# A change to a kernel

A Trainium2 kernel in raw Bass. Each change is traced through the code before it is run; then its result is given, and at the end why.

## The kernel

This version passes the check below. Parts that the changes do not touch are left out, as marked.

~~~python
from contextlib import ExitStack
import concourse.bass as bass
from concourse import mybir
F32 = mybir.dt.float32
BF16 = mybir.dt.bfloat16
I32 = mybir.dt.int32
ALU = mybir.AluOpType
ACT = mybir.ActivationFunctionType
AX_X = mybir.AxisListType.X
P = 128
G = 4
ROW = G * P
# ... lines 13 to 17 left out
def ds(start, size):
    return bass.ds(start, size)
def wait(eng, sem, value):
    if not (isinstance(value, int) and value <= 0):
        eng.wait_ge(sem, value)
class Chain:
    def __init__(self, eng, sem, per, first=0):
        self.eng, self.sem, self.per, self.first = eng, sem, per, first
        self.base, self.n = first, 0
    def body(self, number):
        self.base, self.n = self.first + number * self.per, 0
    def step(self, ins):
        ins.then_inc(self.sem, 1)
        self.n += 1
    def wait(self, n=None):
        self.eng.wait_ge(self.sem, self.base + (self.n if n is None else n))
def gnn_program(nc, x, src, dst, edge_attr_2, edge_attr_32, node_vec1, node_vec1_n2,
                spline_w, root_w, att_w, bias, gine_eps, gine_w1, gine_b1, gine_w2, gine_b2, out):
    N, D = x.shape
    E = src.shape[0]
    K = 5
    LAST = gine_eps.shape[0] - 1
    assert P % D == 0 and spline_w.shape[0] == K * K
    B = P // D
    COLS = -(-N // P)
    NT = COLS * P
# ... lines 44 to 49 left out
    assert CHUNKS % 2 == 0 and 0 < TAIL < CH
    HALF = CHUNKS // 2
    STEPS = [list(range(0, CH, STEP)), list(range(0, TAIL, STEP))]
    NSTEP = CHUNKS * len(STEPS[0]) + len(STEPS[1])
    SLOT_USES = (HALF + 1, HALF)
    MAIN = E // P
    REST = E - MAIN * P
    TILES = -(-(MAIN + 1) // (2 * G)) * 2 * G
    NG = TILES // G
    assert TILES > MAIN + 1 - (REST == 0) and MAIN % G == 2
    TRASH = NT
    RT = NT + ROW
    SW = D + 3
    AW = D + 1
    def dram(name, rows, width):
        return nc.dram_tensor(name, (rows, width), F32).ap()
    state = [dram("state_even", RT, SW), dram("state_odd", RT, SW)]
    agg = [None, dram("agg_1", RT, AW), dram("agg_2", RT, D), dram("agg_3", RT, D)]
    xt = [x, dram("x_1", NT, D), dram("x_2", NT, D), dram("x_3", NT, D)]
    with ExitStack() as ctx:
        def sb(name, shape, dt=F32):
            return ctx.enter_context(nc.sbuf_tensor(name, shape, dt))
        def sem(name):
            return ctx.enter_context(nc.semaphore(name))
        def pair(name):
            return [sem(name + "_0"), sem(name + "_1")]
        xs = sb("xs", [P, COLS, D])
        src_row = sb("src_row", [P, TILES], I32)
        dst_row = sb("dst_row", [P, TILES], I32)
        src_key = sb("src_key", [P, TILES])
        dst_key = sb("dst_key", [P, TILES])
        src_rel = sb("src_rel", [P, TILES])
        dst_rel = sb("dst_rel", [P, TILES])
        dst_first = sb("dst_first", [P, TILES], I32)
        attr2 = sb("attr2", [P, TILES, 2])
        hat = [sb("hat0", [P, TILES, K]), sb("hat1", [P, TILES, K])]
        ident = sb("ident", [P, P])
        earlier = sb("earlier", [P, ROW])
        earlier_own = sb("earlier_own", [P, P], BF16)
# ... lines 89 to 95 left out
        w_a = sb("w_a", [P, K, D])
        w_b = sb("w_b", [D, K, D])
        w1 = sb("w1", [P, P])
        w2 = sb("w2", [P, P])
        b1 = sb("b1", [P, 1])
        b2 = sb("b2", [P, 1])
        eps1 = sb("eps1", [P, 1])
        one = sb("one", [P, 1])
        ln_eps = sb("ln_eps", [P, 1])
        cj = hat[0][:, :, :].rearrange("p t k -> p (t k)")[:, 0:COLS]
        deg = hat[0][:, :, :].rearrange("p t k -> p (t k)")[:, COLS:2 * COLS]
        ci = hat[1][:, :, :].rearrange("p t k -> p (t k)")[:, 0:COLS]
        xg = [sb(f"xg{k}", [P, G, D]) for k in range(2)]
        src_at = [sb(f"src_at{k}", [P, G], I32) for k in range(2)]
        dst_at = [sb(f"dst_at{k}", [P, G], I32) for k in range(2)]
        first_at = [sb(f"first_at{k}", [P, G], I32) for k in range(2)]
        key_at = [sb(f"key_at{k}", [P, G]) for k in range(2)]
        st = [sb(f"st{k}", [P, G, SW]) for k in range(2)]
        st_new = [sb(f"st_new{k}", [P, G, SW]) for k in range(2)]
        msg = [sb(f"msg{k}", [P, G, D]) for k in range(2)]
        val = [sb(f"val{k}", [P, G, AW]) for k in range(2)]
        tmax = [sb(f"tmax{k}", [P, 2, G]) for k in range(2)]
        expo = [sb(f"expo{k}", [P, 2, G]) for k in range(2)]
        count = [sb(f"count{k}", [P, G]) for k in range(2)]
# ... lines 120 to 126 stand in the diff
            if start is not None:
                at[0] = start
            n = 1
            for s in shape:
                n *= s
            v = arena[:, at[0]:at[0] + n]
            at[0] += n
            assert at[0] <= ARENA
            if len(shape) == 2:
                v = v.rearrange("p (a b) -> p a b", a=shape[0])
            if len(shape) == 3:
                v = v.rearrange("p (a b c) -> p a b c", a=shape[0], b=shape[1])
            return v
        same = [cut([G, ROW], 0), cut([G, ROW])]
        same16 = [cut([G * ROW // 2], k * G * ROW).bitcast(BF16).rearrange("p (a b) -> p a b", a=G) for k in range(2)]
        apart = cut([G * ROW // 2], 2 * G * ROW).bitcast(BF16).rearrange("p (a b) -> p a b", a=G)
        key_sb = cut([ROW])
        own = cut([G * P // 2]).bitcast(BF16).rearrange("p (a b) -> p a b", a=G)
        rest = cut([G, AW])
        parts = cut([G * PARTS * AW // 2]).bitcast(BF16).rearrange("p (a c w) -> p a c w", a=G, c=PARTS)
        products = cut([sum(range(1, G + 1)) * P])
        logits16 = products[:, 0:G * ROW // 2].bitcast(BF16).rearrange("p (a b) -> p a b", a=G)
        z = cut([G, K, D])
        ty = cut([G, K, D])
# ... lines 151 to 159 stand in the diff
        xT, hT, oT = ([cut([STEP * D]) for _ in range(2)] for _ in range(3))
        scratch = sb("scratch", [P, B, D])
        small = sb("small", [P, 2, 8, CH])
        psum = ctx.enter_context(nc.psum_tensor("psum", [P, 8, 512], F32))
        pool_consts = sem("pool_consts")
        cleared = sem("cleared")
        factors_cleared = sem("factors_cleared")
        pool_turns, sp_turns = sem("pool_turns"), sem("sp_turns")
        edges_in, consts_in, nodes_in, last_stored = sem("edges_in"), sem("consts_in"), sem("nodes_in"), sem("last_stored")
        setup, setup_steps = sem("setup"), sem("setup_steps")
        zeroed = sem("zeroed")
# ... lines 171 to 176 stand in the diff
        x_got, st_got = pair("x_got"), pair("st_got")
        z_ready, z_turned, z_turned_sb, y_ready = sem("z_ready"), sem("z_turned"), sem("z_turned_sb"), sem("y_ready")
        y_used, t_ready, t_row, max_ready = sem("y_used"), sem("t_ready"), sem("t_row"), sem("max_ready")
        key_row, apart_ready, same_ready = sem("key_row"), sem("apart_ready"), sem("same_ready")
        expo_in, expo_out, val_ready, sum_ready, st_ready = (sem("expo_in"), sem("expo_out"), sem("val_ready"),
                                                             sem("sum_ready"), sem("st_ready"))
        key_copied, own_ready, count_ready = sem("key_copied"), sem("own_ready"), sem("count_ready")
        first_ready = sem("first_ready")
        st_sent = pair("st_sent")
        ge = [None] + [sem(f"e{l}_steps") for l in (1, 2, 3)]
        g_rows_at, g_keys_at, g_firsts_at = sem("g_rows_at"), sem("g_keys_at"), sem("g_firsts_at")
        g_got, attr_in = pair("g_got"), pair("attr_in")
        g_key_row, g_same, g_sent_in, g_relu, g_sum, g_sum_sb = (sem("g_key_row"), sem("g_same"), sem("g_sent_in"),
                                                                 sem("g_relu"), sem("g_sum"), sem("g_sum_sb"))
        agg_sent = pair("agg_sent")
        n_steps = [sem(f"n{l}_steps") for l in range(4)]
        n_in = pair("n_in")
        n_expo_in, n_expo_out, n_share, n_scaled = sem("n_expo_in"), sem("n_expo_out"), sem("n_share"), sem("n_scaled")
        n_y, n_centred, n_squared, n_rstd, n_done = (sem("n_y"), sem("n_centred"), sem("n_squared"), sem("n_rstd"),
                                                     sem("n_done"))
        n_shared = sem("n_shared")
        n_var, n_std = sem("n_var"), sem("n_std")
        n_weighted = sem("n_weighted")
        m_h, m_turned, m_turned_sb, m_hid, m_hid_sb, m_out, m_out_sb, m_back, m_back_used = (
            sem("m_h"), sem("m_turned"), sem("m_turned_sb"), sem("m_hid"), sem("m_hid_sb"), sem("m_out"),
            sem("m_out_sb"), sem("m_back"), sem("m_back_used"))
# ... lines 203 to 214 left out
        def sizes(n, c):
            w = min(STEP, n - c) * D
            assert w % P == 0 or w < P
# ... lines 218 to 220 left out
        def chunks(eng, body):
            body(0, 0, CH)
            body(0, 1, CH)
            with eng.Fori(1, HALF - 1) as i:
# ... lines 225 to 238 left out
            return (i + 1, 0, TAIL if isinstance(i, int) and i == HALF - 1 else CH)
        def steps_at(i, s, n, lag):
            per = len(STEPS[0])
            for m in range(len(STEPS[n == TAIL])):
                number = (2 * i + s) * per + m - lag
                if isinstance(number, int) and number < 0:
                    yield None
                elif m >= lag:
                    yield number, (m - lag) % 2, STEPS[0][m - lag], n
                else:
                    yield number, (m - lag) % 2, STEPS[0][m - lag], CH
        def steps_left(lag):
            for m in range(len(STEPS[1]) - lag, len(STEPS[1])):
                number = CHUNKS * len(STEPS[0]) + m
                yield (number, m % 2, STEPS[1][m], TAIL) if m >= 0 else (number, m % 2, STEPS[0][m], CH)
        def groups(eng, body):
            body(0, 0)
            body(0, 1)
            with eng.Fori(1, NG // 2 - 2) as i:
                body(i, 0)
                body(i, 1)
            for i in (NG // 2 - 2, NG // 2 - 1):
                body(i, 0)
# ... lines 262 to 269 stand in the diff
        def after_states(eng):
            for k in range(2):
                eng.wait_ge(st_sent[k], 16 * G * (NG // 2))
        def after_nodes(eng, l):
            for s in range(2):
                eng.wait_ge(x_stored[s], 16 * SLOT_USES[s] * (l + 1))
        def after_edges(eng, l):
            for k in range(2):
                eng.wait_ge(agg_sent[k], 16 * G * (NG // 2) * l)
        def loaded(l, i, s):
            if l == 0:
                return 32 * (i + 1)
            return 32 * SLOT_USES[s] + 16 * ((l - 1) * SLOT_USES[s] + i + 1)
        def last_cols(i, s):
            return max(0, min(CH, LASTP - (2 * i + s) * CH)) if isinstance(i, int) else CH
        assert (2 * HALF - 2) * CH <= LASTP < CHUNKS * CH
        def x_loaded(i, s):
            if not isinstance(i, int):
                return 48 * (i + 1)
            return sum(48 if last_cols(m, s) else 32 for m in range(i + 1))
        def in_layer(l, i, s):
            return l * (CHUNKS + 1) + 2 * i + s
        def attr_loaded(i, k):
# ... lines 293 to 297 left out
        def _(sp):
# ... lines 299 to 303 left out
            sp.dma_start(attr2[:, 0:MAIN, :].rearrange("p t a -> p (t a)"),
                         edge_attr_2[0:MAIN * P, :].rearrange("(p t) a -> p (t a)", p=P)).then_inc(edges_in, 16)
            sp.dma_start(attr2[0:REST, MAIN, :], edge_attr_2[MAIN * P:E, :]).then_inc(edges_in, 16)
            def const(to, of):
                sp.dma_start(to, of).then_inc(consts_in, 16)
# ... lines 309 to 315 left out
            for i in range(K):
                to = w_a[i * D:(i + 1) * D, :, :] if i < B else w_b[:, :, :]
                const(to, spline_w.rearrange("(j i) f o -> i f j o", i=K)[i])
            const(att1[:, :], att_w[0:D].rearrange("(a o) -> a o", a=1).to_broadcast([P, D]))
            const(att2[:, :], att_w[D:2 * D].rearrange("(a o) -> a o", a=1).to_broadcast([P, D]))
            const(bias_b[:, :], bias.rearrange("(a o) -> a o", a=1).to_broadcast([P, D]))
            const(eps1[:, :], gine_eps[LAST:LAST + 1].rearrange("(a o) -> a o", a=1).to_broadcast([P, 1]))
            def load_x(i, s, n):
                wait(sp, turned, (2 * i + s - 1) * len(STEPS[0]))
                sp.sem_inc(sp_turns, 1)
# ... lines 326 to 328 left out
                sp.dma_start(to[0:HEAD, 0:n * D], x_head[:, ds(c, n * D)]).then_inc(x_in[s], 16)
                sp.dma_start(to[HEAD:P - 1, 0:n * D], x_mid[:, ds(c, n * D)]).then_inc(x_in[s], 16)
                have = last_cols(i, s)
                if have:
                    sp.dma_start(to[P - 1:P, 0:have * D], x_last[:, ds(c, have * D)]).then_inc(x_in[s], 16)
            def store_init(i, s, n):
                sp.wait_ge(rooted, 2 * i + s + 1)
                c = cols(i, s) * SW
                for t in range(2):
                    sp.dma_start(table(state[t], SW)[:, ds(c, n * SW)],
                                 node_in[s][0][:, 0:n, :].rearrange("p c w -> p (c w)")).then_inc(init_stored[s], 16)
                    if n == TAIL:
                        sp.dma_start(state[t][NT:RT, :].rearrange("(p c) w -> p (c w)", p=P),
# ... lines 342 to 347 left out
            with sp.Fori(1, HALF - 1) as i:
# ... lines 349 to 355 left out
            def load_attr(i, k):
# ... lines 357 to 363 left out
                sp.dma_start(attr[k][:, :, :].rearrange("p t w -> p (t w)"),
                             edge_attr_32[0:MAIN * P, :].rearrange("(p t) w -> p (t w)", p=P)[
                                 :, ds((2 * i + k) * (G * D), G * D)]).then_inc(attr_in[k], 16)
            def load_nodes(l):
                def body(i, s, n):
# ... lines 369 to 372 left out
                    if l == 0:
                        c = cols(i, s) * SW
                        for t in range(2):
                            sp.dma_start(node_in[s][t][:, 0:n, :].rearrange("p c w -> p (c w)"),
                                         table(state[t], SW)[:, ds(c, n * SW)]).then_inc(n_in[s], 16)
                    else:
                        w = AW if l == 1 else D
                        sp.dma_start(node_in[s][0].rearrange("p c w -> p (c w)")[:, 0:n * w],
                                     table(agg[l], w)[:, ds(cols(i, s) * w, n * w)]).then_inc(n_in[s], 16)
                return body
            def store_nodes(l, i, s, n):
                c = cols(i, s) * D
                if l == 2:
                    sp.wait_ge(n_weighted, 2 * i + s + 1)
                    sp.dma_start(table(xt[3], D)[:, ds(c, n * D)],
                                 node_in[s][1].rearrange("p c w -> p (c w)")[:, 0:n * D]).then_inc(x_stored[s], 16)
                    return
                sp.wait_ge(n_done, in_layer(l, i, s) + 1)
                if l < 3:
                    sp.dma_start(table(xt[l + 1], D)[:, ds(c, n * D)], xs_flat[:, ds(c, n * D)]).then_inc(x_stored[s], 16)
                else:
                    sp.dma_start(out_head[:, ds(c, n * D)], xs_flat[0:HEAD, ds(c, n * D)]).then_inc(out_stored[s], 16)
                    sp.dma_start(out_mid[:, ds(c, n * D)], xs_flat[HEAD:P - 1, ds(c, n * D)]).then_inc(out_stored[s], 16)
            def nodes(l):
                load = load_nodes(l)
                for i in range(2):
                    for s in range(2):
                        load(i, s, CH)
                with sp.Fori(2, HALF) as i:
                    for s in range(2):
                        load(i, s, CH)
                        store_nodes(l, i - 2, s, CH)
                load(HALF, 0, TAIL)
                for i in (HALF - 2, HALF - 1):
# ... lines 407 to 418 stand in the diff
            for v, to in ((node_vec1, cj), (node_vec1_n2, ci)):
                for a, b in ((0, HEAD), (HEAD, P - 1)):
                    sp.dma_start(to[a:b, :], v[a * COLS:b * COLS, :].rearrange("(p c) a -> p (c a)", p=b - a)).then_inc(nodes_in, 16)
                sp.dma_start(to[P - 1:P, 0:LASTP], v[(P - 1) * COLS:N, :].rearrange("(p c) a -> p (c a)", p=1)).then_inc(nodes_in, 16)
            groups(sp, load_attr)
            for l in (1, 2, 3):
                after_edges(sp, l)
                nodes(l)
            sp.dma_start(out_last, xs_flat[P - 1:P, 0:LASTP * D]).then_inc(last_stored, 16)
            for s in range(2):
                sp.wait_ge(out_stored[s], 32 * SLOT_USES[s])
            sp.wait_ge(last_stored, 16)
        @block.gpsimd
        def _(pool):
            nc.gpsimd.memset(ident[:, :], 0.0)
            nc.gpsimd.memset(earlier[:, :], 1.0).then_inc(pool_consts, 1)
            nc.gpsimd.iota(spare_i[:, :], [[P, G]], base=TRASH, channel_multiplier=1)
            pool.wait_ge(pool_consts, 1)
            nc.gpsimd.affine_select(out=ident[:, :], in_=ident[:, :], compare_op=ALU.not_equal, fill=1.0,
                                    base=0, pattern=[[-1, P]], channel_multiplier=1)
            nc.gpsimd.affine_select(out=earlier[:, ROW - P:ROW], in_=earlier[:, ROW - P:ROW], compare_op=ALU.is_gt,
                                    fill=0.0, base=0, pattern=[[-1, P]], channel_multiplier=1)
            nc.gpsimd.affine_select(out=key_sb[:, 0:P], in_=earlier[:, 0:P], compare_op=ALU.is_gt,
                                    fill=0.0, base=0, pattern=[[1, P]], channel_multiplier=-1).then_inc(pool_consts, 1)
            def gather(to, of, rows, done):
                pool.sem_inc(pool_turns, 1)
                for t in range(G):
                    nc.gpsimd.indirect_dma_start(to[:, t, :], None, of, bass.IndirectOffsetOnAxis(rows[:, t:t + 1], 0),
                                                 bounds_check=of.shape[0] - 1, oob_is_err=True).then_inc(done, 16)
            def scatter(to, rows, of, done, **add):
                pool.sem_inc(pool_turns, 1)
# ... lines 450 to 455 stand in the diff
                pool.wait_ge(st_ready, 2 * i + k + 1)
                pool.wait_ge(first_ready, 2 * i + k + 1)
                scatter(state[k], first_at[k], st_new[k], st_sent[k])
            def body0(i, k):
                pool.wait_ge(rows_at, 2 * i + k + 1)
                wait(pool, st_sent[k], 16 * G * i)
                gather(st[k], state[k], src_at[k], st_got[k])
                if not (isinstance(i, int) and 2 * i + k == 0):
                    send_states(i - 1 + k, 1 - k)
                for ahead in (2, 3) if isinstance(i, int) and 2 * i + k == 0 else (3,):
                    if not is_last(i, k, ahead):
                        pool.wait_ge(dst_rows_at, 2 * i + k + ahead + 1)
                        pool.wait_ge(z_ready, 2 * i + k + ahead - 1)
                        gather_x((k + ahead) % 2)
# ... lines 470 to 475 stand in the diff
            def nodes(l):
                def flat(t, n):
                    return t.rearrange("p c w -> p (c w)")[:, 0:n * D].rearrange("p (c w) -> p c w", w=D)
                def factor(f, n):
                    return f.unsqueeze(2).to_broadcast([P, n, D])
                def scale(i, s, n):
                    if l == 0:
                        pool.wait_ge(n_share, 2 * i + s + 1)
                        v, f = node_in[s][1][:, 0:n, 2:2 + D], small[:, s, 3, 0:n]
                    else:
                        pool.wait_ge(n_in[s], loaded(l, i, s))
                        v, f = flat(node_in[s][0], n), (deg if l == 2 else ci)[:, ds(cols(i, s), n)]
                    ins = nc.gpsimd.tensor_tensor(v, v, factor(f, n), ALU.mult)
                    if l == 0:
                        ins.then_inc(n_shared, 1)
                        pool.wait_ge(n_shared, 2 * i + s + 1)
                        pool.sem_inc(pool_turns, 1)
                        ins = nc.gpsimd.tensor_tensor(v, v, xs[:, ds(cols(i, s), n), :], ALU.add)
                    ins.then_inc(n_scaled, 1)
                def finish(i, s, n):
                    x_now = xs[:, ds(cols(i, s), n), :]
                    if l != 2:
                        pool.wait_ge(n_rstd, in_layer(l, i, s) + 1)
                        pool.sem_inc(pool_turns, 1)
                        nc.gpsimd.tensor_tensor(x_now, y[s][:, 0:n, :], factor(small[:, s, 7, 0:n], n),
                                                ALU.mult).then_inc(n_done, 1)
                    else:
                        pool.wait_ge(n_done, in_layer(l, i, s) + 1)
                        wait(pool, x_stored[s], 16 * (2 * SLOT_USES[s] + i))
                        nc.gpsimd.tensor_tensor(flat(node_in[s][1], n), x_now, factor(cj[:, ds(cols(i, s), n)], n),
                                                ALU.mult).then_inc(n_weighted, 1)
# ... lines 507 to 520 left out
            def edges(l):
                def get(i, k):
                    pool.wait_ge(g_rows_at, (l - 1) * NG + 2 * i + k + 1)
                    gather(xg[k], xt[l], src_at[k], g_got[k])
                def body(i, k):
                    g = (l - 1) * NG + 2 * i + k
                    pool.wait_ge(g_sum_sb, g + 1)
                    pool.wait_ge(g_firsts_at, g + 1)
                    wait(pool, agg_sent[1 - k], 16 * G * ((l - 1) * (NG // 2) + i + k))
                    scatter(agg[l], first_at[k], sums[k][:, :, 0:AW if l == 1 else D], agg_sent[k], compute_op=ALU.add)
# ... lines 531 to 545 left out
        def _(act):
# ... lines 547 to 554 left out
            def stage_dst(i, k):
                copy(dst_at[k][:, :], dst_row[:, ds((2 * i + k) * G, G)]).then_inc(dst_rows_at, 1)
            def stage_keys(i, k, key, done):
                copy(key_at[k][:, :], key[:, ds((2 * i + k) * G, G)]).then_inc(done, 1)
            def stage_src(i, k, done):
                copy(src_at[k][:, :], src_row[:, ds((2 * i + k) * G, G)]).then_inc(done, 1)
# ... lines 561 to 565 left out
            def turned0(i, k):
# ... lines 567 to 569 left out
                copy(zt_a, bank(2))
                copy(zt_b[0:D, :], psum[0:D, 3, :]).then_inc(z_turned_sb, 1)
            def key_row0(i, k):
# ... lines 573 to 575 left out
                copy(key_sb, bank(0)).then_inc(key_copied, 1)
# ... lines 577 to 584 left out
            def body0(i, k):
                g = 2 * i + k
                if not is_last(i, k, 3):
                    act.wait_ge(z_ready, g + 2)
# ... lines 589 to 605 left out
            act.wait_ge(z_ready, 1)
# ... lines 607 to 611 left out
            def nodes(l):
                def square(i, s, n):
# ... lines 614 to 616 left out
                    nc.scalar.activation(sq[s][:, 0:n, :], y[s][:, 0:n, :], ACT.Square, scale=D ** -0.5).then_inc(n_squared, 1)
# ... lines 618 to 672 left out
            def edges(l):
# ... lines 674 to 676 left out
                def body(i, k):
                    g = (l - 1) * NG + 2 * i + k
                    act.wait_ge(g_got[k], 16 * G * ((l - 1) * (NG // 2) + i + 1))
# ... lines 680 to 687 left out
                    wait(act, agg_sent[k], 16 * G * ((l - 1) * (NG // 2) + i))
                    if l > 1:
                        copy(first_at[k][:, :], dst_first[:, ds((2 * i + k) * G, G)]).then_inc(g_firsts_at, 1)
                    act.wait_ge(g_sum, g + 1)
                    w = AW if l == 1 else D
# ... lines 693 to 702 left out
        def _(pe):
# ... lines 704 to 730 left out
            def rows_of(to, column):
                for t in range(G):
                    last = nc.tensor.transpose(to[:, t * P:(t + 1) * P], column[:, t:t + 1].to_broadcast([P, P]),
# ... lines 734 to 740 left out
            def turn0(i, k):
                g = 2 * i + k
                pe.wait_ge(z_ready, g + 1)
# ... lines 744 to 749 left out
            def spline0(i, k):
# ... lines 751 to 753 left out
                for t in range(G):
                    o = psum[:, 4 + t // 2, t % 2 * K * D:(t % 2 + 1) * K * D]
                    nc.tensor.matmul(o, zt_a[:, t * P:(t + 1) * P], w_a[:, :, :].rearrange("p j o -> p (j o)"),
# ... lines 757 to 781 left out
            def sum0(i, k):
# ... lines 783 to 786 left out
                sum_shared(k, same16[k], lambda b: parts[:, b, :, :].rearrange("p c w -> p (c w)"),
                           PARTS * AW, sum_ready)
# ... lines 789 to 810 left out
            def edges(l):
                def prepare(i, k):
                    g = (l - 1) * NG + 2 * i + k
# ... lines 814 to 816 left out
                def body(i, k):
                    g = (l - 1) * NG + 2 * i + k
# ... lines 819 to 823 left out
                    else:
                        pe.wait_ge(g_got[k], 16 * G * ((l - 1) * (NG // 2) + i + 1))
                    wait(pe, g_sum_sb, g - 1)
                    of = val[k] if l == 1 else xg[k]
                    sum_shared(k, same[k], lambda b: of[:, b, :], AW if l == 1 else D, g_sum)
# ... lines 829 to 872 left out
                    while any(left):
                        for stage, steps in zip((hidden, result, turn_back), left):
                            if steps:
                                stage(*steps.pop(0))
        @block.vector
        def _(dve):
            v = nc.vector
            begin = Chain(dve, setup_steps, 0)
            def link(ins):
                begin.step(ins)
                begin.wait()
            v.memset(src_row[:, MAIN:TILES], -1)
            v.memset(dst_row[:, MAIN:TILES], -1)
            for t in (root, w1, w2):
                v.memset(t[:, :], 0.0)
            v.memset(attr2[:, MAIN:TILES, :], 0.0).then_inc(cleared, 1)
            dve.wait_ge(edges_in, 16 * 6)
            dve.wait_ge(pool_consts, 2)
            for row, key in ((src_row, src_key), (dst_row, dst_key)):
                v.tensor_copy(key[:, :], row[:, :])
            link(v.tensor_copy(spare[:, :], spare_i[:, :]))
            for row, key in ((src_row, src_key), (dst_row, dst_key)):
                v.tensor_scalar(row[:, :], key[:, :], 0.0, None, ALU.max)
            v.memset(one[:, :], 1.0)
            v.memset(ln_eps[:, :], LN_EPS)
            v.memset(one16[:, :], 1.0)
            v.tensor_copy(earlier_own[:, :], key_sb[:, 0:P])
            link(v.memset(zeros, 0.0))
            for key, rel in ((src_key, src_rel), (dst_key, dst_rel)):
                link(v.tensor_tensor(rel[:, :].rearrange("p (n t) -> p n t", t=G),
                                     key[:, :].rearrange("p (n t) -> p n t", t=G),
                                     spare[:, :].unsqueeze(1).to_broadcast([P, NG, G]), ALU.subtract))
                link(v.scalar_tensor_tensor(out=rel[:, :], in0=key[:, :], scalar=0.0, in1=rel[:, :],
                                            op0=ALU.is_ge, op1=ALU.mult))
            dve.sem_inc(setup, 1)
            dve.wait_ge(consts_in, 16 * (5 * B + K + 4))
            link(v.tensor_tensor(scratch[:, :, :], root[:, 0:P].rearrange("p (a b) -> p a b", a=B),
                                 att1[:, :].unsqueeze(1).to_broadcast([P, B, D]), ALU.mult))
            link(v.tensor_reduce(root[:, P:P + B], scratch[:, :, :], AX_X, ALU.add))
            link(v.tensor_tensor(root[:, 0:P], root[:, 0:P], ident[:, :], ALU.add))
            link(v.tensor_scalar(eps1[:, :], eps1[:, :], 1.0, None, ALU.add))
            for s in range(2):
                link(v.memset(node_in[s][0], 0.0))
                link(v.memset(node_in[s][0][:, :, 1], NEG_BIG))
            dve.sem_inc(setup, 1)
            def root_body(i, s, n):
                wait(dve, init_stored[s], 32 * i)
                for step, k, c, n in steps_at(i, s, n, 0):
                    w = min(STEP, n - c)
                    nb, per = -(-w // B), min(B, w)
                    dve.wait_ge(mixed, step + 1)
                    o = psum[:, 2 + k, 0:nb * (P + B)].rearrange("p (b f) -> p b f", f=P + B)
                    v.tensor_tensor(
                        xs[:, ds(cols(i, s) + c, w), :].rearrange("p (b a) d -> p b a d", b=nb),
                        o[:, :, 0:per * D].rearrange("p b (a d) -> p b a d", d=D),
                        bias_b[:, :].unsqueeze(1).unsqueeze(1).to_broadcast([P, nb, per, D]), ALU.add)
                    v.tensor_copy(node_in[s][0][:, c:c + w, 0].rearrange("p (b a) -> p b a", b=nb),
                                  o[:, :, P:P + per]).then_inc(unmixed, 1)
# ... lines 931 to 946 stand in the diff
                                              op0=ALU.is_equal, op1=ALU.mult))
                c.wait()
                for t in to[1:]:
                    v.tensor_tensor(t, count[k][:, :], spare[:, :], ALU.add)
                v.tensor_tensor(to[0], count[k][:, :], spare[:, :], ALU.add).then_inc(done, 1)
            def count_earlier(k):
                for a in range(G):
                    w = (a + 1) * P
                    at = a * (a + 1) // 2 * P
                    last = v.tensor_tensor_reduce(out=products[:, at:at + w], in0=same[k][:, a, 0:w],
                                                  in1=earlier[:, ROW - w:ROW], scale=1.0, scalar=0.0,
                                                  op0=ALU.mult, op1=ALU.add, accum_out=count[k][:, a:a + 1])
                c.step(last)
            def knots0(i, k):
                g = 2 * i + k
                dve.wait_ge(x_got[k], 16 * G * (i + 1))
                wait(dve, z_turned, g)
                h = hat[0][:, ds(g * G, G), :]
                v.tensor_tensor(z, xg[k][:, :, :].unsqueeze(2).to_broadcast([P, G, K, D]),
                                h.unsqueeze(3).to_broadcast([P, G, K, D]), ALU.mult).then_inc(z_ready, 1)
            def apart0(i, k):
                g = 2 * i + k
                dve.wait_ge(key_copied, g + 1)
                wait(dve, same_ready, g)
                for a in range(G):
                    last = v.tensor_scalar(apart[:, a, :], key_sb, key_at[k][:, a:a + 1], NEG_BIG,
                                           ALU.not_equal, ALU.mult)
                last.then_inc(apart_ready, 1)
            def own0(i, k):
# ... lines 976 to 978 left out
                for a in range(G):
                    last = v.tensor_tensor(own[:, a, :], same16[k][:, a, a * P:(a + 1) * P], earlier_own[:, :], ALU.mult)
                last.then_inc(own_ready, 1)
            def message0(i, k):
                g = 2 * i + k
                dve.wait_ge(y_ready, g + 1)
                h = hat[1][:, ds(g * G, G), :]
                for b in range(2):
                    last = v.tensor_tensor(
                        ty[:, 2 * b:2 * b + 2, :, :],
                        psum[:, 4 + b, 0:2 * K * D].rearrange("p (t j o) -> p t j o", t=2, j=K),
                        h[:, 2 * b:2 * b + 2, :].unsqueeze(3).to_broadcast([P, 2, K, D]), ALU.mult)
                last.then_inc(y_used, 1)
                dve.wait_ge(y_used, g + 1)
                c.step(v.tensor_reduce(msg[k][:, :, :], ty.rearrange("p t j o -> p t o j"), AX_X, ALU.add))
                c.wait()
                c.step(v.tensor_tensor(lw, msg[k][:, :, :], att2[:, :].unsqueeze(1).to_broadcast([P, G, D]), ALU.mult))
                c.wait()
                v.tensor_reduce(tmax[k][:, 0, :], lw, AX_X, ALU.add).then_inc(t_ready, 1)
            def first0(i, k):
                dve.wait_ge(count_ready, 2 * i + k + 1)
                wait(dve, st_sent[k], 16 * G * i)
                first_edges(k, psum[:, 6 + k, 500:500 + G], src_rel[:, ds((2 * i + k) * G, G)],
                            [first_at[k][:, :]], first_ready)
            def max0(i, k):
                for a in range(G):
                    last = v.tensor_tensor_reduce(out=logits16[:, a, :], in0=apart[:, a, :], in1=bank(1), scale=1.0,
                                                  scalar=NEG_BIG, op0=ALU.add, op1=ALU.max,
                                                  accum_out=tmax[k][:, 1, a:a + 1])
                last.then_inc(max_ready, 1)
            def body0(i, k):
# ... lines 1010 to 1019 left out
                c.step(v.tensor_tensor(u, u, st[k][:, :, 0].unsqueeze(1).to_broadcast([P, 2, G]), ALU.add))
                c.wait()
                c.step(v.scalar_tensor_tensor(out=u, in0=u, scalar=SLOPE, in1=u, op0=ALU.mult, op1=ALU.max))
# ... lines 1023 to 1034 left out
                v.tensor_tensor(val[k][:, :, 0:D], msg[k][:, :, :],
                                expo[k][:, 0, :].unsqueeze(2).to_broadcast([P, G, D]), ALU.mult)
                c.step(v.tensor_copy(val[k][:, :, D], expo[k][:, 0, :]))
                c.wait()
                c.step(v.tensor_copy(parts[:, :, 0, :], val[k][:, :, :]))
                c.wait()
                c.step(v.tensor_tensor(rest, val[k][:, :, :], parts[:, :, 0, :], ALU.subtract))
                c.wait()
                c.step(v.tensor_copy(parts[:, :, 1, :], rest))
                c.wait()
                v.tensor_tensor(parts[:, :, 2, :], rest, parts[:, :, 1, :], ALU.subtract).then_inc(val_ready, 1)
                if ahead:
                    dve.wait_ge(t_row, g + 2)
                    dve.wait_ge(max_ready, g + 1)
                c.step(v.tensor_tensor(st_new[k][:, :, 2:SW], st[k][:, :, 2:SW],
                                       expo[k][:, 1, :].unsqueeze(2).to_broadcast([P, G, AW]), ALU.mult))
                if ahead:
                    max0(j, o)
                    own0(j, o)
                dve.wait_ge(sum_ready, g + 1)
                c.step(v.tensor_reduce(rest, bank(6 + k, G * PARTS * AW).rearrange(
                    "p (t c w) -> p t w c", t=G, c=PARTS), AX_X, ALU.add))
                c.wait()
                v.tensor_tensor(st_new[k][:, :, 2:SW], st_new[k][:, :, 2:SW], rest, ALU.add).then_inc(st_ready, 1)
# ... lines 1059 to 1064 stand in the diff
            knots0(0, 1)
            message0(0, 0)
            apart0(0, 0)
            own0(0, 0)
            dve.wait_ge(t_row, 1)
            first0(0, 0)
            max0(0, 0)
            c.first, c.per = c.n, E0_STEPS
            groups(dve, body0)
            def nodes(l):
                c = Chain(dve, n_steps[l], N_STEPS[l])
                def front(i, s, n, halfway):
                    q = in_layer(l, i, s)
                    sm = lambda j: small[:, s, j, 0:n]
                    wide = lambda a: a.unsqueeze(2).to_broadcast([P, n, D])
                    x_now = xs[:, ds(cols(i, s), n), :]
                    yy = y[s][:, 0:n, :]
                    if l == 0:
                        dve.wait_ge(n_in[s], loaded(l, i, s))
                        a, b = (t[:, 0:n, :] for t in node_in[s])
                        c.step(v.tensor_tensor(sm(2), a[:, :, 1], b[:, :, 1], ALU.max))
                        c.wait()
                        v.tensor_tensor(sm(0), a[:, :, 1], sm(2), ALU.subtract)
                        v.tensor_tensor(sm(1), b[:, :, 1], sm(2), ALU.subtract).then_inc(n_expo_in, 1)
                        dve.wait_ge(n_expo_out, 2 * i + s + 1)
                        v.tensor_tensor(sm(5), a[:, :, 2 + D], sm(0), ALU.mult)
                        c.step(v.tensor_tensor(sm(6), b[:, :, 2 + D], sm(1), ALU.mult))
                        c.wait()
                        c.step(v.tensor_tensor(sm(2), sm(5), sm(6), ALU.add))
                        c.wait()
                        c.step(v.tensor_scalar(sm(2), sm(2), DEN_EPS, None, ALU.add))
# ... lines 1096 to 1098 left out
                        v.tensor_tensor(sm(3), sm(1), sm(2), ALU.mult).then_inc(n_share, 1)
                        c.step(v.tensor_tensor(sm(4), sm(0), sm(2), ALU.mult))
                        c.wait()
                        c.step(v.tensor_tensor(a[:, :, 2:2 + D], a[:, :, 2:2 + D], wide(sm(4)), ALU.mult))
# ... lines 1103 to 1106 left out
                        c.step(v.tensor_tensor(yy, a[:, :, 2:2 + D], b[:, :, 2:2 + D], ALU.add))
                        c.wait()
                    elif l == 1:
                        wait(dve, n_done, q - 1)
                        for step, k, c0, n_ in steps_at(i, s, n, 0):
                            w = min(STEP, n_ - c0)
                            dve.wait_ge(m_back, step + 1)
                            v.tensor_tensor(y[s][:, c0:c0 + w, :],
                                            psum[:, 6 + k, 0:w * D].rearrange("p (c d) -> p c d", d=D),
                                            xs[:, ds(cols(i, s) + c0, w), :], ALU.add).then_inc(m_back_used, 1)
                        halfway()
                        dve.wait_ge(m_back_used, step + 1)
                    else:
# ... lines 1120 to 1122 left out
                        c.step(v.tensor_tensor(yy, a, x_now, ALU.add))
                        halfway()
                        c.wait()
                    c.step(v.tensor_reduce(sm(5), yy, AX_X, ALU.add))
                    c.wait()
                    c.step(v.tensor_scalar(sm(5), sm(5), 1.0 / D, None, ALU.mult))
                    c.wait()
                    v.tensor_tensor(yy, yy, wide(sm(5)), ALU.subtract).then_inc(n_centred, 1)
                def variance(i, s, n):
                    dve.wait_ge(n_squared, in_layer(l, i, s) + 1)
                    v.tensor_reduce(small[:, s, 6, 0:n], sq[s][:, 0:n, :], AX_X, ALU.add).then_inc(n_var, 1)
                def back(i, s, n):
# ... lines 1135 to 1137 left out
                    if l == 2:
                        dve.wait_ge(n_rstd, q + 1)
                        v.tensor_tensor(xs[:, ds(cols(i, s), n), :], y[s][:, 0:n, :],
                                        small[:, s, 7, 0:n].unsqueeze(2).to_broadcast([P, n, D]),
                                        ALU.mult).then_inc(n_done, 1)
                def mlp_input(i, s, n):
                    dve.wait_ge(n_in[s], loaded(l, i, s))
                    wait(dve, m_turned, (2 * i + s - 1) * len(STEPS[0]))
                    a = node_in[s][0].rearrange("p c w -> p (c w)")[:, 0:n * AW].rearrange("p (c w) -> p c w", w=AW)
                    v.tensor_copy(deg[:, ds(cols(i, s), n)], a[:, :, D])
                    v.scalar_tensor_tensor(
                        out=node_in[s][1].rearrange("p c w -> p (c w)")[:, 0:n * D].rearrange("p (c w) -> p c w", w=D),
                        in0=xs[:, ds(cols(i, s), n), :], scalar=eps1[:, 0:1], in1=a[:, :, 0:D],
                        op0=ALU.mult, op1=ALU.add).then_inc(m_h, 1)
                def body(i, s, n):
# ... lines 1153 to 1159 left out
                    assert c.n == N_STEPS[l]
# ... lines 1161 to 1173 left out
            def edges(l):
                nonlocal c
                c = Chain(dve, ge[l], 2)
                def body(i, k):
                    c.body(2 * i + k)
                    g = (l - 1) * NG + 2 * i + k
# ... lines 1180 to 1186 left out
                    if l == 1:
                        dve.wait_ge(attr_in[k], attr_loaded(i, k))
                        dve.wait_ge(g_got[k], 16 * G * (i + 1))
                        v.tensor_tensor(xg[k][:, :, :], xg[k][:, :, :], attr[k][:, :, :], ALU.add).then_inc(g_sent_in, 1)
# ... lines 1191 to 1194 left out
                        cs = ds((2 * i + k) * G, G)
# ... lines 1196 to 1198 left out
            for l in (1, 2, 3):
# ... lines 1200 to 1202 left out
                if l == 1:
                    after_nodes(dve, 1)
                    link(v.tensor_scalar(deg[:, :], deg[:, :], 1.0, None, ALU.max))
# ... lines 1206 to 1210 left out
def kernel(**inputs):
# ... lines 1212 to 1217 left out
    for name in _INS:
        a = _np.ascontiguousarray(inputs[name])
        arrays[f"in_{name}_dram"] = a
        args.append(nc.dram_tensor(f"in_{name}_dram", a.shape, _mybir.dt.from_np(a.dtype), kind="ExternalInput").ap())
    for i, (shape, dtype) in enumerate(_OUTS):
        dt = _mybir.dt.from_np(_np.dtype(dtype))
        args.append(nc.dram_tensor(f"out_{i}_dram", shape, dt, kind="ExternalOutput").ap())
# ... lines 1225 to 1228 left out
~~~

## The check

Each version is built for the chip and then run in the instruction-level simulator with its race detector on. The run must end, and the outputs must be finite and agree with the reference within bounds. A version can fail by a data race, a semaphore race, a deadlock, NaN or inf, wrong values, a read of memory that it has not written, or a refusal by the build. The simulator fills memory that was never written with NaN and refuses most reads of bytes that still belong to an earlier tile. The race detector takes semaphore waits and drains, with what follows from them, as order. Queue order serves between TensorE's matmuls and transposes, except in the row-tile case below; on another engine it does not order a compute instruction's write after an earlier compute instruction's read, whatever the distance. It also counts as data races, when nothing orders them, two engines on one PSUM bank and 32-partition quadrant, reads included; two matmuls from different row tiles of one tiling mode into one bank and quadrant; and two Pool instructions in which different Q7 cores both read or both write the same 16 partitions, the cores being counted from each operand's start partition. A wait on an engine's compute instruction covers its earlier compute instructions. Most reads of SBUF or PSUM bytes last written under another tensor's name are refused, padding included.

## Change 1, to the kernel above

~~~diff
--- before.py
+++ after.py
@@ -120,7 +120,6 @@
         attr = [sb(f"attr{k}", [P, G, D]) for k in range(2)]
         sums = [sb(f"sums{k}", [P, G, AW]) for k in range(2)]
         ARENA = 15168
-        ZERO0 = 1048
         arena = sb("arena", [P, ARENA])
         at = [0]
         def cut(shape, start=None):
@@ -151,9 +150,8 @@
         zt_a = cut([ROW])
         zt_b = cut([ROW])
         lw = cut([G, D])
-        assert at[0] <= ARENA - ZERO0
-        ZERO = ZERO0
-        zeros = cut([ZERO], ARENA - ZERO)
+        ZERO_COLS = -(-(RT // P) // (NG - 8))
+        zeros = cut([ZERO_COLS * AW])
         node_in = [[cut([CH, SW], 0), cut([CH, SW])], [cut([CH, SW]), cut([CH, SW])]]
         y = [cut([CH, D]), cut([CH, D])]
         sq = [cut([CH, D]), cut([CH, D])]
@@ -171,6 +169,7 @@
         x_in = pair("x_in")
         turned, turned_sb, mixed, unmixed = sem("turned"), sem("turned_sb"), sem("mixed"), sem("unmixed")
         rooted = sem("rooted")
+        hat_steps, hats_ready = sem("hat_steps"), sem("hats_ready")
         init_stored = pair("init_stored")
         e0 = sem("e0_steps")
         rows_at, keys_at, dst_rows_at = sem("rows_at"), sem("keys_at"), sem("dst_rows_at")
@@ -262,8 +261,10 @@
                 body(i, 1)
         def is_last(i, k, ahead):
             return isinstance(i, int) and 2 * i + k + ahead >= NG
+        ZERO_GROUPS = RT // P // ZERO_COLS
+        ZERO_REST = RT // P - ZERO_GROUPS * ZERO_COLS
         def after_zeroing(eng):
-            eng.wait_ge(zeroed, 16 * 3)
+            eng.wait_ge(zeroed, 16 * 3 * (ZERO_GROUPS + (ZERO_REST > 0)))
         def after_initial(eng):
             for s in range(2):
                 eng.wait_ge(init_stored[s], 32 * SLOT_USES[s] + 32 * (1 - s))
@@ -407,12 +408,18 @@
                     for s in range(2):
                         store_nodes(l, i, s, CH)
                 store_nodes(l, HALF, 0, TAIL)
+            def clear(first, n):
+                for t in agg[1:]:
+                    w = t.shape[1]
+                    sp.dma_start(t.rearrange("(p c) w -> p (c w)", p=P)[:, ds(first * w, n * w)],
+                                 zeros[:, 0:n * w]).then_inc(zeroed, 16)
             after_initial(sp)
-            for t in agg[1:]:
-                per = RT // P * t.shape[1]
-                piece = max(n for n in range(1, ZERO + 1) if per % n == 0)
-                sp.dma_start(t.rearrange("(p c) w -> p (c w)", p=P).rearrange("p (a b) -> p a b", b=piece),
-                             zeros[:, 0:piece].unsqueeze(1).to_broadcast([P, per // piece, piece])).then_inc(zeroed, 16)
+            with sp.Fori(0, ZERO_GROUPS) as i:
+                sp.wait_ge(z_ready, i + 1)
+                sp.sem_inc(sp_turns, 1)
+                clear(i * ZERO_COLS, ZERO_COLS)
+            if ZERO_REST:
+                clear(ZERO_GROUPS * ZERO_COLS, ZERO_REST)
             after_states(sp)
             nodes(0)
             sp.wait_ge(factors_cleared, 1)
@@ -450,6 +457,21 @@
                 for t in range(G):
                     nc.gpsimd.indirect_dma_start(to, bass.IndirectOffsetOnAxis(rows[:, t:t + 1], 0), of[:, t, :], None,
                                                  bounds_check=RT - 1, oob_is_err=True, **add).then_inc(done, 16)
+            def knot_weights():
+                hats = Chain(pool, hat_steps, 0)
+                up = sq[0].rearrange("p c w -> p (c w)")[:, 0:TILES]
+                def link(ins):
+                    hats.step(ins)
+                    hats.wait()
+                link(nc.gpsimd.tensor_scalar(attr2[:, :, :], attr2[:, :, :], float(K - 1), 0.0, ALU.mult, ALU.max))
+                link(nc.gpsimd.tensor_scalar(attr2[:, :, :], attr2[:, :, :], float(K - 1), None, ALU.min))
+                for d in range(2):
+                    for n in range(K):
+                        link(nc.gpsimd.tensor_scalar(up, attr2[:, :, d], -1.0, float(n + 1), ALU.mult, ALU.add))
+                        link(nc.gpsimd.tensor_scalar(hat[d][:, :, n], attr2[:, :, d], float(1 - n), None, ALU.add))
+                        link(nc.gpsimd.tensor_tensor(hat[d][:, :, n], hat[d][:, :, n], up, ALU.min))
+                    link(nc.gpsimd.tensor_scalar(hat[d][:, :, :], hat[d][:, :, :], 0.0, None, ALU.max))
+                pool.sem_inc(hats_ready, 1)
             def gather_x(k):
                 gather(xg[k], xt[0], dst_at[k], x_got[k])
             def send_states(i, k):
@@ -470,6 +492,7 @@
             for k in range(2):
                 pool.wait_ge(dst_rows_at, k + 1)
                 gather_x(k)
+            knot_weights()
             after_initial(pool)
             groups(pool, body0)
             send_states(NG // 2 - 1, 1)
@@ -931,16 +954,6 @@
                 dve.wait_ge(unmixed, step + 1)
                 dve.sem_inc(rooted, 1)
             chunks(dve, root_body)
-            p4 = attr2[:, :, :]
-            link(v.tensor_scalar(p4, p4, float(K - 1), 0.0, ALU.mult, ALU.max))
-            link(v.tensor_scalar(p4, p4, float(K - 1), None, ALU.min))
-            up = zt_a[:, 0:TILES]
-            for d in range(2):
-                for n in range(K):
-                    link(v.tensor_scalar(up, attr2[:, :, d], -1.0, float(n + 1), ALU.mult, ALU.add))
-                    link(v.tensor_scalar(hat[d][:, :, n], attr2[:, :, d], float(1 - n), None, ALU.add))
-                    link(v.tensor_tensor(hat[d][:, :, n], hat[d][:, :, n], up, ALU.min))
-                link(v.tensor_scalar(hat[d][:, :, :], hat[d][:, :, :], 0.0, None, ALU.max))
             c = Chain(dve, e0, 0)
             def first_edges(k, counts, rel, to, done):
                 c.step(v.scalar_tensor_tensor(out=count[k][:, :], in0=counts, scalar=0.0, in1=rel,
@@ -1059,6 +1072,7 @@
                 if ahead:
                     first0(j, o)
                     assert c.n == E0_STEPS or is_last(i, k, 2), c.n
+            dve.wait_ge(hats_ready, 1)
             after_initial(dve)
             c.per = 0
             knots0(0, 0)
~~~

### Trace

1. Hunks in order.
- `ZERO0 = 1048` goes.
- `zeros` moves from the arena's end to directly after `lw`, with width `ZERO_COLS * AW`.
- Semaphores `hat_steps` and `hats_ready` are added.
- `ZERO_GROUPS` and `ZERO_REST` appear, and `after_zeroing` expects 48 per piece.
- SP clears `agg` piecewise, paced by `z_ready`.
- Pool gains `knot_weights`, touching `attr2`, `hat` and `up = sq[0]`, called after the first two `gather_x`.
- DVE loses the hat block, whose `up` was in `zt_a`.
- DVE waits for `hats_ready` before `knots0(0, 0)`.

2. Sizes. `attr` is `[P, G, D]`, filled from `edge_attr_32`, so D = 32, SW = 35, AW = 33 and B = 4. `parts` is indexed 0, 1 and 2 and reduced over c, so PARTS = 3. The old ZERO0 of 1048 is 8 × 131. With N = 100000, COLS = 782 and RT // P = 786 = 6 × 131, and 786 × 32 = 24 × 1048, which fits the old piece. The dimension lines are left out, so this is an inference checked in step 3.

3. Arena, second layout from offset 0: four `[CH, SW]`, two `y` and two `sq` make 268·CH, and six `STEP * D` pieces make 192·STEP. ARENA = 15168 = 268 × 48 + 192 × 12. STEP = 12 also suits the DVE view, since 3 × 132 = 396 words fit a bank. CH = 48 gives 782 = 16 × 48 + 14, an even CHUNKS with TAIL 14. LASTP = 100000 − 127 × 782 = 686, inside the asserted 672 ≤ LASTP < 768. The sizes agree. `node_in` spans 0..6720, `y` 6720..9792, `sq[0]` 9792..11328, `sq[1]` 11328..12864 and `xT` 12864..13632.

4. Arena, first layout: `same` ends at 4096, `apart` at 5120, `key_sb` at 5632, `own` at 5888, `rest` at 6020, `parts` at 6218, `products` at 7498, `z` at 8138, `ty` at 8778, `zt_a` at 9290, `zt_b` at 9802 and `lw` at 9930. So `zeros` now begins at 9930, inside `sq[0]`. Before, it began at 14120, in `hT`/`oT` territory.

5. How wide is `up`? It is `sq[0]...[:, 0:TILES]`, covering 9792..9792+TILES. It misses `zeros` only if TILES ≤ 138. `deg` takes `[:, COLS:2 * COLS]` of the `hat[0]` view of width 5·TILES, so 5·TILES ≥ 1564 and TILES ≥ 313. Therefore `up` reaches at least 10105. The exact E is not printed. For E = 50000, MAIN = 390 (390 % 4 = 2), TILES = 392, NG = 98, ZERO_COLS = ceil(786/90) = 9, and `zeros` is 9930..10227 while `up` is 9792..10184.

6. Who writes `zeros` last before it is read? DVE does `link(v.memset(zeros, 0.0))` during setup. Pool reaches `knot_weights` only after `dst_rows_at` 1 and 2. Staged destination rows depend on DVE setup; the exact ACT wait is left out. Pool then writes `up` ten times. The last, d = 1 and n = 4, gives `-attr2 + 5` with attr2 clamped to 0..4, so every element is at least 1. Padding columns give 5. No printed line zeroes this region again.

7. Could SP read `zeros` before Pool spoils it? SP waits `z_ready >= i + 1`. The first `z_ready` increment is in `knots0(0, 0)`, after `dve.wait_ge(hats_ready, 1)`. Pool issues `sem_inc(hats_ready, 1)` after its last `hats.wait()`. A sequencer increment alone is not completion, as the Trainium skill's PSUM page warns, but `link` waits for every preceding instruction. The order is thus sound, and it guarantees that the first clear sees the spoiled values.

8. First clear, i = 0: `clear(0, 9)` sends `zeros[:, 0:297]` to `agg_1`. Words 0..253 hold `up`, values between 1 and 5, and the rest 0. `agg_2` and `agg_3` take 288 words with the same prefix. A middle trip, i = 43, writes columns 387..395 likewise. The last, i = 86, writes 774..782, and the rest writes 783..785, wholly from spoiled words. Coverage is 87 × 9 + 3 = 786, so extent is correct; content is not.

9. Effect: Pool's `scatter(..., compute_op=ALU.add)` adds onto `agg[l]`. `mlp_input` takes `a[:, :, D]` as degree and `a[:, :, 0:D]` as the sum, so most nodes gain offsets of 1 to 5. Degrees rise also. Layers 2 and 3 add the same offsets. The values remain finite; normalisation does not remove offsets that vary over features and mix with messages.

10. Counts: `after_zeroing` expects 16·3·88 and `clear` is called 88 times with three DMAs each. `z_ready` reaches NG = 98, above the 87 needed, so SP does not stall for lack of increments. `is_last` and the group loops are untouched.

11. Pool legality: all operands are SBUF and fp32. Each Pool step is separated by a semaphore wait. `attr2` is ready behind `cleared` and `edges_in` through DVE setup. PE and DVE consume `hat` after `hats_ready`. Whether the root stage's input buffer `to` is `sq[0]` is in left-out lines.

12. Another suspicion: does ACT's square in `nodes(0)`, which writes `sq[0]`, race with clear DMAs still reading `zeros`? SP does not wait on `zeroed` before `nodes(0)`, and the Trainium skill's DMA page says only the full completion count proves a DMA finished. The callers of `after_zeroing` are left out, so a race is possible there but not shown.

13. Weighing: the overlap of `up` with `zeros` follows on every schedule, from the arena sums and TILES ≥ 313, and yields finite wrong aggregates. The possible data race rests on unseen waits and ranks second. The forecast is wrong values.

Verdict before the run: it gives wrong values (chance of passing: 4 in 100).

### Result

The version was refused by the build.

~~~text
AssertionError: tensor_tensor on nc.gpsimd: min with in0 dt.float32, in1 dt.float32 and out dt.float32 has no Pool-engine datapath: with a floating-point out the Pool engine runs only pow, or add, subtract and mult on floating-point inputs (neuron-cc: NCC_IBIR766 "the Pool engine only supports pow/add/subtract/mult for float TensorTensor", or NCC_IXCG966 / NCC_IXCG083 when in0 is a 32- or 64-bit integer); use nc.vector.tensor_tensor
  line 1239, in kernel: gnn_program(nc, *args)
  line 438, in gnn_program: @block.gpsimd
  line 495, in _: knot_weights()
  line 472, in knot_weights: link(nc.gpsimd.tensor_tensor(hat[d][:, :, n], hat[d][:, :, n], up, ALU.min))
~~~

## Trying a fix

The message stops at line 472: `tensor_tensor` on `nc.gpsimd` with `ALU.min` and float32 operands has no Pool datapath. The change moved this combine from `v` on DVE to Pool. The printed Pool tensor_tensor calls otherwise use mult and add, both allowed. The repair must form the same hat from permitted operations. With a = x + 1 - n and b = n + 1 - x, a and b sum to 2, so capping both at 1 leaves one factor at 1; their product, floored at 0, equals the old floored minimum. Keeping it on Pool preserves the move. Step 5 names a second fault: `up` from 9792 crosses `zeros` from 9930. Both go into the last words of the old 1048-word reserve, so neither depends on left-out users of `sq[0]`.

~~~diff
--- before.py
+++ after.py
@@ -152,5 +152,6 @@
         lw = cut([G, D])
         ZERO_COLS = -(-(RT // P) // (NG - 8))
-        zeros = cut([ZERO_COLS * AW])
+        zeros = cut([ZERO_COLS * AW], ARENA - TILES - ZERO_COLS * AW)
+        up = cut([TILES])
         node_in = [[cut([CH, SW], 0), cut([CH, SW])], [cut([CH, SW]), cut([CH, SW])]]
         y = [cut([CH, D]), cut([CH, D])]
@@ -460,5 +461,4 @@
             def knot_weights():
                 hats = Chain(pool, hat_steps, 0)
-                up = sq[0].rearrange("p c w -> p (c w)")[:, 0:TILES]
                 def link(ins):
                     hats.step(ins)
@@ -469,6 +469,7 @@
                     for n in range(K):
                         link(nc.gpsimd.tensor_scalar(up, attr2[:, :, d], -1.0, float(n + 1), ALU.mult, ALU.add))
-                        link(nc.gpsimd.tensor_scalar(hat[d][:, :, n], attr2[:, :, d], float(1 - n), None, ALU.add))
-                        link(nc.gpsimd.tensor_tensor(hat[d][:, :, n], hat[d][:, :, n], up, ALU.min))
+                        link(nc.gpsimd.tensor_scalar(up, up, 1.0, None, ALU.min))
+                        link(nc.gpsimd.tensor_scalar(hat[d][:, :, n], attr2[:, :, d], float(1 - n), 1.0, ALU.add, ALU.min))
+                        link(nc.gpsimd.tensor_tensor(hat[d][:, :, n], hat[d][:, :, n], up, ALU.mult))
                     link(nc.gpsimd.tensor_scalar(hat[d][:, :, :], hat[d][:, :, :], 0.0, None, ALU.max))
                 pool.sem_inc(hats_ready, 1)
~~~

The build should accept the product, and the hats keep their values. With TILES = 392 and ZERO_COLS = 9, `zeros` and `up` take 689 words, disjoint and inside the old 1048. That region stayed reserved until zeroing ended, so the possible race of step 12 on `sq[0]` also goes. Remaining risks are a build rule against add followed by min on Pool, inferred sizes, and a left-out wait that does not suit the new pacing; these seem small. Chance of passing: 83 in 100.

The patched version passed the check.

The run confirms that the build takes the product and add-then-min on Pool, and that the result passes the simulator; it was not run on a chip. The patch cures the refusal and keeps the work on Pool. It gives up the scratch in `sq[0]` and the place of `zeros` after `lw`, and adds one `tensor_scalar` per knot. The two moves were not tested alone; `up` at the end of `sq[0]` would also miss `zeros`. "That region stayed reserved until zeroing ended" is a guess at left-out waits.

## Why change 1 failed

The deciding rule is the message's: with a floating-point output, Pool's two-tensor form runs only pow, or add, subtract and mult on floating-point inputs. The one-tensor calls before it, one with max and one with min, were accepted, so the limit concerns the two-tensor form. In the kernel before the change the Vector engine ran this line, which protected it.

The overlap in step 5 follows from the code with the inferred sizes, but no run showed it.

On a chip. The build refuses this version, so no program exists and nothing reaches a chip.

The trace in hindsight. Step 11 went wrong: "Pool legality: all operands are SBUF and fp32." It checked memory and dtype and assumed that the moved ALU operations are available on Pool in either form. Asking of each moved call whether the new engine runs that operation, in that form, on floats would have met the refusal before any value was computed.

Step 11 also says that PE consumes `hat`. The printed readers are DVE's `knots0` and `message0`.

Steps 4 to 8 recount correctly given the inferred sizes. The overlap of `up` with `zeros` is a sound finding from the code, but the build ended first. Step 13 ranked that fault first although a build refusal comes before any run. The possible race of step 12 stays undecided: the patched version moves `zeros` out of `sq[0]`, so its pass does not tell whether the left-out waits would have ordered the square after the clears.

To carry over. When elementwise work moves from the Vector engine to Pool, check each call's ALU operation together with its form and dtype, not only its memory: here a float `tensor_tensor` with min was refused, while `tensor_scalar` with min and max was accepted.
